# A change to a kernel

A Trainium2 kernel in raw Bass. Each change is traced through the code before it is run; then its result is given, and at the end why.

## The inputs

From the reference program:

~~~python
kernel_name = 'mk_gnn_preln_d1_gnn_r32_f8d3ec'
~~~

The reference program's inputs, by name, type and shape:

~~~text
x: float32 [50000, 128]
src: int32 [25000]
dst: int32 [25000]
L0_gnn_W1_0: float32 [256, 128]
L0_gnn_b1_0: float32 [128]
L0_gnn_W2_0: float32 [128, 128]
L0_gnn_b2_0: float32 [128]
L0_gnn_ln_g0: float32 [128]
L0_gnn_ln_b0: float32 [128]
L0_gnn_W1_1: float32 [256, 128]
L0_gnn_b1_1: float32 [128]
L0_gnn_W2_1: float32 [128, 128]
L0_gnn_b2_1: float32 [128]
L0_gnn_ln_g1: float32 [128]
L0_gnn_ln_b1: float32 [128]
~~~

## The kernel

This version passes the check below. Parts that the changes do not touch are left out, as marked.

~~~python
from contextlib import ExitStack
import concourse.bass as bass
from concourse import mybir
F32 = mybir.dt.float32
BF16 = mybir.dt.bfloat16
I32 = mybir.dt.int32
ALU = mybir.AluOpType
ACT = mybir.ActivationFunctionType
AX = mybir.AxisListType
P = 128
EPS = 1e-5
SLOPE = 0.01
HALO = 8
WIDE = P + 2 * HALO
K = 4
# ... lines 16 to 25 stand in the diff
def build(nc, x, src, dst, weights, out):
    N, D = x.shape
    E = src.shape[0]
    NODE_TILES = -(-N // P)
    ROW = 2 * P
    PAIRS = -(-E // ROW)
    EDGE_TILES = 2 * PAIRS
    NPAD = -(-N // (4 * P)) * 4 * P
    SUM_TILES = NPAD // P + 1
    GROUPS = EDGE_TILES // K
    assert EDGE_TILES % K == 0
    COLS = K * P
    SLOTS = GROUPS * COLS
    SPAN = HALO + ROW + HALO
    NODE_GROUPS = NPAD // COLS
# ... lines 41 to 49 left out
    dst_dram = nc.dram_tensor("dst_lines", [EDGE_TILES, WIDE], F32, kind="Internal").ap()
    count_dram = nc.dram_tensor("counts", [SLOTS], BF16, kind="Internal").ap()
    b_dram = nc.dram_tensor("b_rows", [SLOTS + P, D + 1], F32, kind="Internal").ap()
    starts_dram = nc.dram_tensor("starts", [STARTS], I32, kind="Internal").ap()
    with ExitStack() as ctx:
        def sb(name, shape, dt=F32):
            return ctx.enter_context(nc.sbuf_tensor(name, shape, dt))
# ... lines 57 to 60 left out
        e_h1T = sb("e_h1T", [P, GROUPS, COLS])
# ... lines 62 to 70 left out
        ident = sb("ident", [P, P])
# ... lines 72 to 91 left out
        const_rows = sb("const_rows", [1, 2, D])
# ... lines 93 to 111 left out
        eps_col = sb("eps_col", [P, 1])
# ... lines 113 to 119 left out
        w1 = [sb(f"w1_{l}", [P, 2, D]) for l in range(2)]
        w1d = [sb(f"w1d_{l}", [P, D]) for l in range(2)]
        w2 = [sb(f"w2_{l}", [P, D]) for l in range(2)]
        vec_col = sb("vec_col", [P, 4])
        slope_b1 = sb("slope_b1", [P, 1])
# ... lines 125 to 129 left out
        psum = [ctx.enter_context(nc.psum_tensor(f"psum{i}", [P, K, P], F32)) for i in range(8)]
# ... lines 131 to 153 left out
        const_out = sem("const_out")
# ... lines 155 to 167 left out
        g_zero = h1_flat[:, 15 * COLS + P:15 * COLS + 2 * P]
# ... lines 169 to 171 left out
        node_out = [sem(f"node_out{k}") for k in range(3)]
        edge_vector = per_layer("edge_vector")
        edge_tensor = per_layer("edge_tensor")
        edge_in = per_layer("edge_in")
        edge_out = per_layer("edge_out")
        sums_zeroed = sem("sums_zeroed")
# ... lines 178 to 187 stand in the diff
        e_same = sb("e_same", [P, RM, K, WIDE])
        e_yT = sb("e_yT", [P, COLS])
        e_zs = sb("e_zs", [P, COLS])
        e_v = sb("e_v", [P, 2, COLS])
        e_yn = sb("e_yn", [P, K, D])
        e_rows = sb("e_rows", [P, RP, K, D + 1])
        w_win = sb("w_win", [P, RW, K, D + 1])
        w_rel = sb("w_rel", [P, RW, K])
        w_oh = sb("w_oh", [P, RH, K, P])
        w_out = sb("w_out", [P, RO, K, D])
        n_stats = sb("n_stats", [P, 12, 6])
# ... lines 199 to 204 left out
        n_inv = sb("n_inv", [P, 12])
        q_sum = sb("q_sum", [P, 2, K])
        q_root = sb("q_root", [P, 2, K])
        q_inv = sb("q_inv", [P, 2, K])
        n_shift = sb("n_shift", [P, 12])
        xi_in = [sem(f"xi_in{k}") for k in range(RX)]
        xj_in = [[sem(f"xj_in{l}_{k}") for k in range(RX)] for l in range(2)]
        line_in = [[sem(f"line_in{l}_{k}") for k in range(RB)] for l in range(2)]
        rows_out = [[sem(f"rows_out{l}_{k}") for k in range(RP)] for l in range(2)]
        win_in = [[sem(f"win_in{l}_{k}") for k in range(RW)] for l in range(2)]
        x_in = [sem(f"x_in{k}") for k in range(RX)]
        stored = [[sem(f"stored{l}_{k}") for k in range(RO)] for l in range(2)]
        stats_made, sums_made, gaps_made, vars_made = sem("stats_made"), sem("sums_made"), sem("gaps_made"), sem("vars_made")
        rooted, inv_made, shift_made = per_layer("rooted"), per_layer("inv_made"), sem("shift_made")
        normed, i_normed = sem("normed"), sem("i_normed")
        hj_turned, hj_copied = sem("hj_turned"), sem("hj_copied")
        z_summed, z_sloped, z_made, hid_made = per_layer("z_summed"), sem("z_sloped"), sem("z_made"), per_layer("hid_made")
        m_summed, m_made, same_made = sem("m_summed"), sem("m_made"), per_layer("same_made")
        y_summed, yT_copied = per_layer("y_summed"), per_layer("yT_copied")
        y_turned, y_normed = sem("y_turned"), sem("y_normed")
        n_turned, scaled, leaked = sem("n_turned"), sem("scaled"), sem("leaked")
        rows_summed, rows_made, last_set = sem("rows_summed"), per_layer("rows_made"), sem("last_set")
        count_in = [[sem(f"count_in{l}_{k}") for k in range(RC)] for l in range(2)]
        m_finished, squared = sem("m_finished"), sem("squared")
        nodes_sloped, nodes_raised = sem("nodes_sloped"), sem("nodes_raised")
        rel_made, oh_made = per_layer("rel_made"), per_layer("oh_made")
        placed, nodes_made = per_layer("placed"), sem("nodes_made")
        hi_turned, hi_copied = sem("hi_turned"), sem("hi_copied")
        b_h, b_z, b_m, b_e, b_f, b_p = psum[0], psum[1], psum[2], psum[5], psum[6], psum[7]
        b_y = (psum[3], psum[4])
        def flat(bank):
            return bank[:, :, :].rearrange("p a b -> p (a b)")
# ... lines 237 to 277 left out
        def scalar_general(act):
            act.wait_ge(weights_made, 1)
            for k in range(3):
                with act.Fori(0, NODE_TILES) as n:
                    act.wait_ge(node_vector[k], NODE_V[k] * n + 2)
                    nc.scalar.activation(g_root[:, 0:1], g_mean[:, 1:2], ACT.Sqrt,
                                         bias=eps_col[:, 0:1]).then_inc(node_root[k], 1)
# ... lines 285 to 347 left out
        def tensor_general(pe):
            for l in range(2):
                with pe.Fori(0, EDGE_TILES) as t:
# ... lines 351 to 353 left out
                    nc.tensor.transpose(psum[0][:, 0, :], g_key[:, :], ident[:, :]).then_inc(edge_tensor[l], 1)
                    pe.wait_ge(edge_in[l], 48 * t + 48)
                    for c in range(2):
                        last = nc.tensor.transpose(psum[1][:, c, :], g_rows[:, c, :], ident[:, :])
                    last.then_inc(edge_tensor[l], 1)
                    after(8)
                    nc.tensor.matmul(psum[2][:, 0, :], g_hT[:, 0, :], w1d[l][:, :], start=True, stop=False)
                    nc.tensor.matmul(psum[2][:, 0, :], g_hT[:, 1, :], w1[l][:, 1, :], start=False,
                                     stop=True).then_inc(edge_tensor[l], 1)
                    after(10)
                    nc.tensor.transpose(psum[3][:, 0, :], g_hid[:, 1, :], ident[:, :]).then_inc(edge_tensor[l], 1)
                    after(11)
                    nc.tensor.matmul(psum[4][:, 0, :], g_hidT[:, :], w2[l][:, :], start=True,
                                     stop=True).then_inc(edge_tensor[l], 1)
# ... lines 368 to 375 stand in the diff
            return g // ring + 1
        def need(eng, semaphore, count):
            if count > 0:
                eng.wait_ge(semaphore, count)
        def load_nodes(eng, to, w, signal):
            first = w * COLS
            if first + COLS <= N:
                eng.dma_start(to[:, :, :], x[first:first + COLS, :].rearrange("(j p) d -> p j d", p=P)).then_inc(signal, 16)
            else:
                whole = (N - first) // P
                for j in range(whole):
                    eng.dma_start(to[:, j, :], x[first + j * P:first + (j + 1) * P, :]).then_inc(signal, 16)
                eng.dma_start(to[0:N % P, whole, :], x[N - N % P:N, :]).then_inc(signal, 16)
# ... lines 389 to 391 left out
        def store_nodes(eng, l, w):
            first, signal, rows = w * COLS, stored[l][w % RO], w_out[:, w % RO, :, :]
            if l == 0 or first + COLS <= N:
                eng.dma_start((h_dram[1], out)[l][first:first + COLS, :].rearrange("(j p) d -> p j d", p=P), rows).then_inc(signal, 16)
            else:
                whole = (N - first) // P
                eng.dma_start(out[first:first + whole * P, :].rearrange("(j p) d -> p j d", p=P), rows[:, 0:whole, :]).then_inc(signal, 16)
                eng.dma_start(out[N - N % P:N, :], rows[0:N % P, whole, :]).then_inc(signal, 16)
        def all_stored(l, slot):
            return 16 * len(range(slot, NODE_GROUPS, RO)) + (16 if l == 1 and slot == (NODE_GROUPS - 1) % RO else 0)
        def windows(u):
# ... lines 403 to 454 stand in the diff
            if l == 0:
                need(pool, normed, g - RX + 1)
                need(pool, i_normed, g - RX + 1)
                for k in range(K):
                    pool.indirect_dma_start(e_x[:, slot, 0, k, :], None, table,
                                            bass.IndirectOffsetOnAxis(dst_idx[:, g * K + k:g * K + k + 1], 0)).then_inc(xi_in[slot], 16)
            else:
                need(pool, z_made, g - RX + 1)
                if g < RX:
                    pool.wait_ge(normed, GROUPS)
            for k in range(K):
                pool.indirect_dma_start(e_x[:, slot, 1, k, :], None, table,
                                        bass.IndirectOffsetOnAxis(src_cols[:, g * K + k:g * K + k + 1], 0)).then_inc(xj_in[l][slot], 16)
        def pool_fast(pool):
            for g in range(RX, GROUPS):
                gather(pool, 0, g)
            for slot in range(RO):
                pool.wait_ge(stored[0][slot], all_stored(0, slot))
# ... lines 473 to 483 stand in the diff
            return lo, hi
        norms = [s for s in range(STEPS[0]) if columns(s)[0] < columns(s)[1]]
        def scalar_fast(act):
            def take_nodes(w):
                act.wait_ge(placed[0], w + 1)
                if w >= RO:
                    act.wait_ge(stored[0][w % RO], 16 * uses(w - RO, RO))
                nc.scalar.activation(w_out[:, w % RO, :, :], b_p[:, :, :], ACT.Copy).then_inc(nodes_made, 1)
            def raise_nodes(w):
                act.wait_ge(placed[1], w + 1)
                act.wait_ge(nodes_made, NODE_GROUPS + max(w - 1, 0))
                nc.scalar.activation(e_v[:, w % 2, :], flat(b_p), ACT.Copy).then_inc(nodes_sloped, 1)
            def mark_last(l, r):
                if r >= RP:
                    act.wait_ge(rows_out[l][r % RP], 16 * uses(r - RP, RP))
                elif l == 1:
# ... lines 500 to 524 stand in the diff
                    act.wait_ge(vars_made, c + 1)
# ... lines 526 to 531 stand in the diff
                    for k in range(K):
# ... lines 533 to 582 stand in the diff
            def one_hot(l, w):
                dve.wait_ge(win_in[l][w % RW], 64 * uses(w, RW))
                need(dve, placed[l], w - RH + 1)
                if l == 1 and w < RH:
                    dve.wait_ge(placed[0], NODE_GROUPS)
                nc.vector.tensor_scalar(w_rel[0:W, w % RW, :], w_win[0:W, w % RW, :, D], group_neg[0:W, w:w + 1], None,
                                        ALU.add).then_inc(rel_made[l], 1)
                dve.wait_ge(rel_made[l], w + 1)
                nc.vector.tensor_tensor(w_oh[0:W, w % RH, :, :], node_iota[0:W, :, :],
                                        w_rel[0:W, w % RW, :].unsqueeze(2).to_broadcast([W, K, P]), ALU.is_equal).then_inc(oh_made[l], 1)
            def same(l, m):
                dve.wait_ge(line_in[l][m % RB], 16 * uses(m, RB))
                need(dve, y_summed[l], m - RM + 1)
                if l == 1 and m < RM:
                    dve.wait_ge(y_summed[0], GROUPS)
                nc.vector.tensor_tensor(e_same[:, m % RM, :, :], e_line[:, m % RB, :, :],
# ... lines 599 to 621 stand in the diff
                    for c in range(2):
# ... lines 623 to 628 stand in the diff
                    nc.vector.tensor_tensor(n_gap[:, lo:hi], n_stats[:, lo:hi, 1], n_stats[:, lo:hi, 4], ALU.subtract)
                    nc.vector.tensor_tensor(n_sum[:, lo:hi], n_stats[:, lo:hi, 1], n_stats[:, lo:hi, 4], ALU.add)
                    nc.vector.tensor_tensor(n_part[:, lo:hi], n_stats[:, lo:hi, 2], n_stats[:, lo:hi, 5], ALU.add).then_inc(sums_made, 1)
                    dve.wait_ge(sums_made, c + 1)
                    nc.vector.scalar_tensor_tensor(n_gap2[:, lo:hi], n_gap[:, lo:hi], D / 4.0, n_gap[:, lo:hi], ALU.mult,
                                                   ALU.mult).then_inc(gaps_made, 1)
# ... lines 635 to 647 stand in the diff
                    nc.vector.scalar_tensor_tensor(n_shift[:, lo:hi], n_sum[:, lo:hi], -0.5, n_inv[:, lo:hi], ALU.mult,
# ... lines 649 to 673 stand in the diff
                    dve.wait_ge(inv_made[1], n + 1)
                    dve.wait_ge(last_set, n + 1)
                    for k in range(K):
# ... lines 677 to 697 stand in the diff
                if l == 0:
                    need(pe, nodes_made, w)
                else:
                    need(pe, nodes_sloped, w)
                    if w == 0:
                        pe.wait_ge(nodes_made, NODE_GROUPS)
                        pe.wait_ge(const_out, 32)
                for j in range(K):
                    last = nc.tensor.matmul(b_p[:, j, :], w_oh[0:W + 1, w % RH, j, :], w_win[0:W + 1, w % RW, j, 0:D], start=True,
                                            stop=True)
                last.then_inc(placed[l], 1)
            def sum_same(l, y, made):
                def add_same(g, k, lo, hi, bank, at, stop):
                    return nc.tensor.matmul(flat(b_y[bank % 2])[:, at:at + hi - lo], e_m[:, g % RM, k, :], e_same[:, g % RM, k, lo:hi],
                                            start=False, stop=stop)
                need(pe, yT_copied[l], y - 1)
                if l == 1 and y < 2:
                    pe.wait_ge(yT_copied[0], GROUPS)
                if l == 0:
                    pe.wait_ge(count_in[0][y % RC], 16 * uses(y, RC))
                    nc.tensor.matmul(flat(b_y[y % 2]), bias_rows[:, 0, :], e_count[:, y % RC, :], start=True, stop=False)
                else:
                    nc.tensor.matmul(flat(b_y[y % 2]), zero_row[0:1, 0:P], zero_row[0:1, :], start=True, stop=False)
                pe.wait_ge(made, y + 1)
                pe.wait_ge(same_made[l], y + 1)
                if y:
                    add_same(y, 0, 0, HALO, y - 1, COLS - HALO, True).then_inc(y_summed[l], 1)
                add_same(y, 0, HALO, WIDE, y, 0, False)
                if y:
                    add_same(y - 1, K - 1, WIDE - HALO, WIDE, y, 0, False)
                for k in range(1, K - 1):
                    add_same(y, k, 0, WIDE, y, k * P - HALO, False)
                last = add_same(y, K - 1, 0, WIDE - HALO, y, (K - 1) * P - HALO, y == GROUPS - 1)
# ... lines 731 to 759 stand in the diff
                    for k in range(K):
                        last = nc.tensor.transpose(b_f[:, k, :], e_yn[:, k, :], ident[:, :])
                    last.then_inc(n_turned, 1)
                if active(t):
                    pe.wait_ge(yT_copied[0], t + 1)
                    need(pe, y_normed, t)
# ... lines 766 to 786 stand in the diff
                        pe.wait_ge(hi_copied, GROUPS)
                        pe.wait_ge(leaked, GROUPS)
# ... lines 789 to 796 stand in the diff
                    need(pe, rows_made[1], t)
                    if t == 0:
                        pe.wait_ge(y_normed, GROUPS)
                    pe.wait_ge(count_in[1][t % RC], 16 * uses(t, RC))
                    for k in range(K):
                        nc.tensor.matmul(b_e[:, k, :], e_count[:, t % RC, k * P:k * P + P], bias_rows[:, 1, :], start=True, stop=False)
                        if k == 0:
# ... lines 804 to 809 stand in the diff
        @block.sync
        def _(sp):
            sp.wait_ge(masks_made, MASKS)
            full, rest = E // ROW, E % ROW
            for c, a in enumerate((src, dst)):
                sp.dma_start(edge_rows[0:full, c, HALO:HALO + ROW],
                             a[0:full * ROW].rearrange("(p c) -> p c", c=ROW)).then_inc(edges_loaded, 16)
                sp.dma_start(edge_rows[full:PAIRS, c, HALO:HALO + rest],
                             a[full * ROW:E].rearrange("(p c) -> p c", p=1)).then_inc(edges_loaded, 16)
# ... lines 819 to 1064 left out
~~~

## The check

Each version is built for the chip and then run in the instruction-level simulator with its race detector on. The run must end, and the outputs must be finite and agree with the reference within bounds. A version can fail by a data race, a semaphore race, a deadlock, NaN or inf, wrong values, a read of memory that it has not written, or a refusal by the build. The simulator fills memory that was never written with NaN and refuses most reads of bytes that still belong to an earlier tile.

## Change 1, to the kernel above

~~~diff
--- before.py
+++ after.py
@@ -16,10 +16,10 @@
 RX = 4
 RM = 3
 RB = 3
-RW = 4
+RW = 6
 RO = 3
 RC = 3
-RH = 2
+RH = 4
 RP = 3
 W = 112
 PARTS = 3
@@ -178,10 +178,12 @@
         NODE_V = [5, 7, 8]
         EDGE_V, EDGE_T = 13, 6
         e_x = sb("e_x", [P, RX, 2, K, D])
-        e_n = sb("e_n", [P, 2, 2, K, D])
-        e_hT = sb("e_hT", [P, 2, 2, COLS])
-        e_hidT = sb("e_hidT", [P, 2, COLS])
-        z_rows = e_hidT[:, :, :].rearrange("p a (k d) -> p a k d", k=K)
+        e_n = sb("e_n", [P, 2, K, D])
+        e_hT = sb("e_hT", [P, 2, COLS])
+        e_hidT = sb("e_hidT", [P, COLS])
+        z_rows = e_hidT[:, :].rearrange("p (k d) -> p k d", k=K)
+        t_ring = [e_n[:, c, :, :] for c in range(2)] + [e_hT[:, c, :].rearrange("p (k d) -> p k d", k=K) for c in range(2)]
+        RT = 4
         e_m = sb("e_m", [P, RM, K, D])
         e_count = sb("e_count", [PARTS, RC, COLS], BF16)
         e_line = sb("e_line", [P, RB, K, WIDE])
@@ -368,8 +370,9 @@
                     after(12)
                     nc.tensor.matmul(psum[5][:, 0, :], g_same[:, 0, :], g_msg[:, 0, :], start=True,
                                      stop=True).then_inc(edge_tensor[l], 1)
-        R0, R1 = 6, 3
-        STEPS = (GROUPS + R0 + 3, GROUPS + R1 + 3)
+        R0, R1 = 6, 4
+        LINE_AHEAD = 0
+        STEPS = (GROUPS + R0 + 4, GROUPS + R1 + 5)
         def active(g):
             return 0 <= g < GROUPS
         def uses(g, ring):
@@ -403,52 +406,72 @@
             return range(2 * u, 2 * u + 2) if active(u) else ()
         def sp_fast(sp):
             starts = [sp.alloc_register(f"start_{j}") for j in range(K)]
-            for l in range(2):
-                lag = (R0, R1)[l]
-                for s in range(-2, STEPS[l] + 1):
-                    b, q, r = s + (1, 2)[l], s - (1, 0)[l], s - lag
-                    u = r - 1
-                    if active(b):
-                        need(sp, same_made[l], b - RB + 1)
-                        if l == 1 and b < RB:
-                            sp.wait_ge(same_made[0], GROUPS)
-                        sp.dma_start(e_line[:, b % RB, :, :].rearrange("p k c -> p (k c)"),
-                                     dst_dram[b * K:(b + 1) * K, :].rearrange("k c -> (k c)").partition_broadcast(P)).then_inc(line_in[l][b % RB], 16)
-                    if active(q):
-                        need(sp, (y_summed[0], m_finished)[l], q - RC + 1)
-                        if l == 1 and q < RC:
-                            sp.wait_ge(y_summed[0], GROUPS)
-                        sp.dma_start(e_count[:, q % RC, :], count_dram[q * COLS:(q + 1) * COLS].partition_broadcast(PARTS)).then_inc(count_in[l][q % RC], 16)
-                    for w in windows(u - 3):
-                        sp.wait_ge((nodes_made, nodes_raised)[l], w + 1)
-                        store_nodes(sp, l, w)
-                    if l == 1 and s == -2:
+            def load_line(l, b):
+                need(sp, same_made[l], b - RB + 1)
+                if l == 1 and b < RB:
+                    sp.wait_ge(same_made[0], GROUPS)
+                sp.dma_start(e_line[:, b % RB, :, :].rearrange("p k c -> p (k c)"),
+                             dst_dram[b * K:(b + 1) * K, :].rearrange("k c -> (k c)").partition_broadcast(P)).then_inc(line_in[l][b % RB], 16)
+            def load_count(l, q):
+                if q >= RC:
+                    if l == 0:
+                        sp.wait_ge(y_summed[0], max(q - RC, 1))
+                    else:
+                        sp.wait_ge(m_finished, q - RC + 1)
+                elif l == 1:
+                    sp.wait_ge(y_summed[0], GROUPS)
+                sp.dma_start(e_count[:, q % RC, :], count_dram[q * COLS:(q + 1) * COLS].partition_broadcast(PARTS)).then_inc(count_in[l][q % RC], 16)
+            def store_rows(l, r):
+                sp.wait_ge(rows_made[l], r + 1)
+                sp.dma_start(b_dram[r * COLS:(r + 1) * COLS, :].rearrange("(k p) d -> p k d", p=P),
+                             e_rows[:, r % RP, :, :]).then_inc(rows_out[l][r % RP], 16)
+            def load_windows(l, u):
+                last = min(u + 1, GROUPS - 1)
+                for q in range(max(last - RP + 1, 0), last + 1):
+                    sp.wait_ge(rows_out[l][q % RP], 16 * uses(q, RP))
+                for w in windows(u):
+                    need(sp, placed[l], w - RW + 1)
+                    if l == 1 and w < RW:
                         sp.wait_ge(placed[0], NODE_GROUPS)
-                        sp.dma_start(w_win[W:W + 1, :, :, 0:D].rearrange("p w k d -> p (w k) d"), const_rows[0:1, 1, :].unsqueeze(1).to_broadcast([1, RW * K, D])).then_inc(const_out, 16)
-                    if active(r):
-                        sp.wait_ge(rows_made[l], r + 1)
-                        sp.dma_start(b_dram[r * COLS:(r + 1) * COLS, :].rearrange("(k p) d -> p k d", p=P),
-                                     e_rows[:, r % RP, :, :]).then_inc(rows_out[l][r % RP], 16)
-                    for w in windows(u):
-                        last = min(u + 1, GROUPS - 1)
-                        for q in range(max(last - RP + 1, 0), last + 1):
-                            sp.wait_ge(rows_out[l][q % RP], 16 * uses(q, RP))
-                        need(sp, placed[l], w - RW + 1)
-                        if l == 1 and w < RW:
-                            sp.wait_ge(placed[0], NODE_GROUPS)
-                        sp.load(starts, start_row[0:1, w * K:(w + 1) * K])
-                        for j in range(K):
-                            at = sp.snap(starts[j], min_val=0, max_val=E)
-                            sp.dma_start(w_win[0:W, w % RW, j, :], b_dram[bass.ds(at, W), :]).then_inc(win_in[l][w % RW], 16)
-                        if l == 1:
-                            if w < RX:
-                                sp.wait_ge(i_normed, GROUPS)
-                            else:
-                                sp.wait_ge(nodes_raised, w - RX + 1)
-                            load_nodes(sp, e_x[:, w % RX, 0, :, :], w, x_in[w % RX])
-                if l == 1:
-                    for slot in range(RO):
-                        sp.wait_ge(stored[1][slot], all_stored(1, slot))
+                    sp.load(starts, start_row[0:1, w * K:(w + 1) * K])
+                    for j in range(K):
+                        at = sp.snap(starts[j], min_val=0, max_val=E)
+                        sp.dma_start(w_win[0:W, w % RW, j, :], b_dram[bass.ds(at, W), :]).then_inc(win_in[l][w % RW], 16)
+            for s in range(-2, STEPS[0] + 1):
+                if active(s + LINE_AHEAD):
+                    load_line(0, s + LINE_AHEAD)
+                if active(s - 1):
+                    load_count(0, s - 1)
+                for w in windows(s - R0 - 5):
+                    sp.wait_ge(nodes_made, w + 1)
+                    store_nodes(sp, 0, w)
+                if active(s - R0 - 2):
+                    load_windows(0, s - R0 - 2)
+                if active(s - R0):
+                    store_rows(0, s - R0)
+            for s in range(-2, STEPS[1] + 1):
+                if active(s + 2):
+                    load_line(1, s + 2)
+                if active(s - 2):
+                    load_count(1, s - 2)
+                if s == -2:
+                    sp.wait_ge(placed[0], NODE_GROUPS)
+                    sp.dma_start(w_win[W:W + 1, :, :, 0:D].rearrange("p w k d -> p (w k) d"), const_rows[0:1, 1, :].unsqueeze(1).to_broadcast([1, RW * K, D])).then_inc(const_out, 16)
+                for w in windows(s - R1 - 6):
+                    sp.wait_ge(nodes_raised, w + 1)
+                    store_nodes(sp, 1, w)
+                for w in windows(s - R1 - 4):
+                    if w < RX:
+                        sp.wait_ge(i_normed, GROUPS)
+                    else:
+                        sp.wait_ge(nodes_raised, w - RX + 1)
+                    load_nodes(sp, e_x[:, w % RX, 0, :, :], w, x_in[w % RX])
+                if active(s - R1 - 2):
+                    load_windows(1, s - R1 - 2)
+                if active(s - R1):
+                    store_rows(1, s - R1)
+            for slot in range(RO):
+                sp.wait_ge(stored[1][slot], all_stored(1, slot))
         def gather(pool, l, g):
             table = x if l == 0 else h_dram[1][0:N, :]
             slot = g % RX
@@ -473,11 +496,12 @@
             for s in range(-2, STEPS[1] + 1):
                 if active(s + 2):
                     gather(pool, 1, s + 2)
-                for w in windows(s - R1 - 4):
+                for w in windows(s - R1 - 5):
                     pool.wait_ge(nodes_made, NODE_GROUPS + w + 1)
                     pool.wait_ge(x_in[w % RX], 16 * uses(w, RX) + loads_of(w) - 16)
-                    pool.tensor_tensor(w_out[:, w % RO, :, :], w_out[:, w % RO, :, :], e_x[:, w % RX, 0, :, :],
-                                       ALU.add).then_inc(nodes_raised, 1)
+                    if w >= RO:
+                        pool.wait_ge(stored[1][w % RO], 16 * uses(w - RO, RO))
+                    pool.tensor_tensor(w_out[:, w % RO, :, :], t_ring[w % RT], e_x[:, w % RX, 0, :, :], ALU.add).then_inc(nodes_raised, 1)
         def columns(s):
             lo = 0 if active(s - 5) else 4
             hi = 12 if active(s) else 4
@@ -500,25 +524,29 @@
                     act.wait_ge(rows_out[0][r], 16 * len(range(r, GROUPS, RP)))
                 return nc.scalar.activation(e_rows[:, r % RP, :, D], last_cols[:, r * K:(r + 1) * K], ACT.Copy)
             for s in range(STEPS[0]):
-                r, t, n, m, z, u = s - R0, s - 4, s - 5, s - 2, s - 1, s - R0 - 3
-                if active(m):
-                    act.wait_ge(m_summed, m + 1)
-                    need(act, y_summed[0], m - RM + 1)
-                    nc.scalar.activation(e_m[:, m % RM, :, :], b_m[:, :, :], ACT.Copy).then_inc(m_made, 1)
-                if active(z):
-                    act.wait_ge(z_summed[0], z + 1)
-                    need(act, hid_made[0], z)
-                    nc.scalar.activation(e_zs[:, :], flat(b_z), ACT.Identity, bias=slope_b1[:, 0:1], scale=SLOPE).then_inc(z_sloped, 1)
+                g1, g2, t, n, r, u = s - 1, s - 2, s - 4, s - 5, s - R0, s - R0 - 4
+                if active(g1):
+                    act.wait_ge(shift_made, norms.index(g1) + 1)
+                    need(act, hi_turned, g1)
+                    for k in range(K):
+                        last = nc.scalar.activation(e_n[:, 0, k, :], e_x[:, g1 % RX, 0, k, :], ACT.Identity,
+                                                    bias=n_shift[:, 4 + k:5 + k], scale=n_inv[:, 4 + k:5 + k])
+                    last.then_inc(i_normed, 1)
+                if active(g2):
+                    act.wait_ge(m_summed, g2 + 1)
+                    need(act, y_summed[0], g2 - RM + 1)
+                    nc.scalar.activation(e_m[:, g2 % RM, :, :], b_m[:, :, :], ACT.Copy).then_inc(m_made, 1)
+                if active(g1):
+                    act.wait_ge(hj_turned, g1 + 1)
+                    need(act, z_summed[0], g1)
+                    nc.scalar.activation(e_hT[:, 1, :], flat(b_h), ACT.Relu).then_inc(hj_copied, 1)
                 if active(t):
                     act.wait_ge(y_summed[0], t + 1)
                     need(act, y_turned, t)
                     nc.scalar.activation(e_yT[:, :], flat(b_y[t % 2]), ACT.Copy).then_inc(yT_copied[0], 1)
-                for w in windows(u)[0:1]:
-                    take_nodes(w)
-                if active(r):
-                    mark_last(0, r)
-                    act.wait_ge(rows_summed, r + 1)
-                    nc.scalar.activation(e_rows[:, r % RP, :, 0:D], b_f[:, :, :], ACT.Copy).then_inc(rows_made[0], 1)
+                if active(g1):
+                    act.wait_ge(hi_turned, g1 + 1)
+                    nc.scalar.activation(e_hT[:, 0, :], flat(b_h), ACT.Relu).then_inc(hi_copied, 1)
                 if s in norms:
                     lo, hi = columns(s)
                     c = norms.index(s)
@@ -526,6 +554,8 @@
                     need(act, inv_made[0], c)
                     nc.scalar.activation(n_root[:, lo:hi], n_var[:, lo:hi], ACT.Sqrt, bias=eps_col[:, 0:1],
                                          scale=1.0 / D).then_inc(rooted[0], 1)
+                for w in windows(u)[0:1]:
+                    take_nodes(w)
                 if active(n):
                     act.wait_ge(shift_made, norms.index(s) + 1)
                     need(act, n_turned, n)
@@ -533,50 +563,45 @@
                         last = nc.scalar.activation(e_yn[:, k, :], b_e[:, k, :], ACT.Identity, bias=n_shift[:, k:k + 1],
                                                     scale=n_inv[:, k:k + 1])
                     last.then_inc(y_normed, 1)
-                if active(s):
-                    act.wait_ge(shift_made, norms.index(s) + 1)
-                    need(act, hi_turned, s - 1)
-                    for k in range(K):
-                        last = nc.scalar.activation(e_n[:, s % 2, 0, k, :], e_x[:, s % RX, 0, k, :], ACT.Identity,
-                                                    bias=n_shift[:, 4 + k:5 + k], scale=n_inv[:, 4 + k:5 + k])
-                    last.then_inc(i_normed, 1)
+                if active(g1):
+                    act.wait_ge(z_summed[0], g1 + 1)
+                    need(act, hid_made[0], g1)
+                    nc.scalar.activation(e_zs[:, :], flat(b_z), ACT.Identity, bias=slope_b1[:, 0:1], scale=SLOPE).then_inc(z_sloped, 1)
+                if active(r):
+                    mark_last(0, r)
+                    act.wait_ge(rows_summed, r + 1)
+                    nc.scalar.activation(e_rows[:, r % RP, :, 0:D], b_f[:, :, :], ACT.Copy).then_inc(rows_made[0], 1)
                 if active(n):
                     act.wait_ge(n_turned, n + 1)
                     need(act, leaked, n)
                     nc.scalar.activation(e_v[:, 0, :], flat(b_f), ACT.Identity, bias=high_b[:, 0:1], scale=vec_col[:, 2:3])
                     nc.scalar.activation(e_v[:, 1, :], flat(b_f), ACT.Identity, bias=low_b[:, 0:1],
                                          scale=slope_g[:, 0:1]).then_inc(scaled, 1)
-                if active(s):
-                    act.wait_ge(hj_turned, s + 1)
-                    need(act, z_summed[0], s - 1)
-                    nc.scalar.activation(e_hT[:, s % 2, 1, :], flat(b_h), ACT.Relu).then_inc(hj_copied, 1)
-                    act.wait_ge(hi_turned, s + 1)
-                    nc.scalar.activation(e_hT[:, s % 2, 0, :], flat(b_h), ACT.Relu).then_inc(hi_copied, 1)
                 for w in windows(u)[1:2]:
                     take_nodes(w)
             for s in range(STEPS[1]):
-                t, n, u = s - 2, s - R1, s - R1 - 3
+                t, y, n, u = s - 2, s - 3, s - R1, s - R1 - 4
+                for w in windows(u)[0:1]:
+                    raise_nodes(w)
+                if active(y):
+                    act.wait_ge(m_finished, y + 1)
+                    need(act, inv_made[1], y - 1)
+                    if y == 0:
+                        act.wait_ge(n_turned, GROUPS)
+                    for k in range(K):
+                        last = nc.scalar.activation(e_yn[:, k, :], b_e[:, k, :], ACT.Square, accum_out=q_sum[:, y % 2, k:k + 1])
+                    last.then_inc(squared, 1)
                 if active(t):
                     act.wait_ge(y_summed[1], t + 1)
                     need(act, m_finished, t)
                     if t == 0:
                         act.wait_ge(y_turned, GROUPS)
                     nc.scalar.activation(e_yT[:, :], flat(b_y[t % 2]), ACT.Copy).then_inc(yT_copied[1], 1)
-                if active(n):
-                    mark_last(1, n).then_inc(last_set, 1)
-                for w in windows(u)[0:1]:
-                    raise_nodes(w)
-                if active(t):
-                    act.wait_ge(m_finished, t + 1)
-                    need(act, inv_made[1], t - 1)
-                    if t == 0:
-                        act.wait_ge(n_turned, GROUPS)
-                    for k in range(K):
-                        last = nc.scalar.activation(e_yn[:, k, :], b_e[:, k, :], ACT.Square, accum_out=q_sum[:, t % 2, k:k + 1])
-                    last.then_inc(squared, 1)
-                    act.wait_ge(squared, t + 1)
-                    nc.scalar.activation(q_root[:, t % 2, :], q_sum[:, t % 2, :], ACT.Sqrt, bias=eps_col[:, 0:1],
+                if active(y):
+                    act.wait_ge(squared, y + 1)
+                    nc.scalar.activation(q_root[:, y % 2, :], q_sum[:, y % 2, :], ACT.Sqrt, bias=eps_col[:, 0:1],
                                          scale=1.0 / D).then_inc(rooted[1], 1)
+                    mark_last(1, y).then_inc(last_set, 1)
                 for w in windows(u)[1:2]:
                     raise_nodes(w)
         def vector_fast(dve):
@@ -599,23 +624,8 @@
                                         dst_cols[:, m * K:(m + 1) * K].unsqueeze(2).to_broadcast([P, K, WIDE]),
                                         ALU.is_equal).then_inc(same_made[l], 1)
             for s in range(STEPS[0]):
-                n, m, v, z, u = s - 5, s - 2, s - R0, s - 1, s - R0 - 3
+                g1, g2, n, v, u = s - 1, s - 2, s - 5, s - R0, s - R0 - 3
                 lo, hi = columns(s)
-                if active(v):
-                    dve.wait_ge(scaled, v + 1)
-                    nc.vector.tensor_tensor(e_h1T[:, v, :], e_v[:, 0, :], e_v[:, 1, :], ALU.max).then_inc(leaked, 1)
-                for w in windows(u)[0:1]:
-                    one_hot(0, w)
-                if active(z):
-                    dve.wait_ge(z_sloped, z + 1)
-                    need(dve, m_summed, z - 1)
-                    nc.vector.scalar_tensor_tensor(e_hidT[:, z % 2, :], flat(b_z), vec_col[:, 0:1], e_zs[:, :], ALU.add,
-                                                   ALU.max).then_inc(hid_made[0], 1)
-                if active(n):
-                    dve.wait_ge(y_turned, n + 1)
-                    for k in range(K):
-                        of_y = nc.vector.bn_stats(n_stats[:, k, :], b_e[:, k, :])
-                    of_y.then_inc(stats_made, 1)
                 if active(s):
                     dve.wait_ge(xi_in[s % RX], 64 * uses(s, RX))
                     dve.wait_ge(xj_in[0][s % RX], 64 * uses(s, RX))
@@ -623,6 +633,11 @@
                         for k in range(K):
                             of_x = nc.vector.bn_stats(n_stats[:, 4 + 4 * c + k, :], e_x[:, s % RX, c, k, :])
                     of_x.then_inc(stats_made, 1)
+                if active(n):
+                    dve.wait_ge(y_turned, n + 1)
+                    for k in range(K):
+                        of_y = nc.vector.bn_stats(n_stats[:, k, :], b_e[:, k, :])
+                    of_y.then_inc(stats_made, 1)
                 if lo < hi:
                     c = norms.index(s)
                     dve.wait_ge(stats_made, min(s + 1, GROUPS) + max(n + 1, 0))
@@ -635,13 +650,16 @@
                     dve.wait_ge(gaps_made, c + 1)
                     need(dve, rooted[0], c)
                     nc.vector.tensor_tensor(n_var[:, lo:hi], n_gap2[:, lo:hi], n_part[:, lo:hi], ALU.add).then_inc(vars_made, 1)
-                if active(m):
-                    same(0, m)
+                if active(v):
+                    dve.wait_ge(scaled, v + 1)
+                    nc.vector.tensor_tensor(e_h1T[:, v, :], e_v[:, 0, :], e_v[:, 1, :], ALU.max).then_inc(leaked, 1)
+                if active(g2):
+                    same(0, g2)
                 if lo < hi:
                     dve.wait_ge(rooted[0], c + 1)
                     if active(n - 1):
                         dve.wait_ge(y_normed, n)
-                    if active(s - 1):
+                    if active(g1):
                         dve.wait_ge(i_normed, s)
                     nc.vector.reciprocal(n_inv[:, lo:hi], n_root[:, lo:hi]).then_inc(inv_made[0], 1)
                     dve.wait_ge(inv_made[0], c + 1)
@@ -649,25 +667,27 @@
                                                    ALU.mult).then_inc(shift_made, 1)
                 if active(s):
                     dve.wait_ge(shift_made, c + 1)
-                    need(dve, hj_turned, s - 1)
-                    for k in range(K):
-                        last = nc.vector.tensor_scalar(e_n[:, s % 2, 1, k, :], e_x[:, s % RX, 1, k, :], n_inv[:, 8 + k:9 + k],
+                    need(dve, hj_turned, s)
+                    for k in range(K):
+                        last = nc.vector.tensor_scalar(e_n[:, 1, k, :], e_x[:, s % RX, 1, k, :], n_inv[:, 8 + k:9 + k],
                                                        n_shift[:, 8 + k:9 + k], ALU.mult, ALU.add)
                     last.then_inc(normed, 1)
-                for w in windows(u)[1:2]:
+                for w in windows(u):
                     one_hot(0, w)
+                if active(g1):
+                    dve.wait_ge(z_sloped, g1 + 1)
+                    need(dve, m_summed, g1)
+                    nc.vector.scalar_tensor_tensor(e_hidT[:, :], flat(b_z), vec_col[:, 0:1], e_zs[:, :], ALU.add,
+                                                   ALU.max).then_inc(hid_made[0], 1)
             def leaky_nodes(w):
                 dve.wait_ge(nodes_sloped, w + 1)
-                if w >= RO:
-                    dve.wait_ge(stored[1][w % RO], 16 * uses(w - RO, RO))
-                else:
-                    dve.wait_ge(stored[0][w], all_stored(0, w))
+                need(dve, nodes_raised, w - RT + 1)
+                if w == 0:
+                    dve.wait_ge(z_summed[0], GROUPS)
                 p_all = e_v[:, w % 2, :].rearrange("p (k d) -> p k d", k=K)
-                nc.vector.scalar_tensor_tensor(w_out[:, w % RO, :, :], p_all, SLOPE, p_all, ALU.mult, ALU.max).then_inc(nodes_made, 1)
+                nc.vector.scalar_tensor_tensor(t_ring[w % RT], p_all, SLOPE, p_all, ALU.mult, ALU.max).then_inc(nodes_made, 1)
             for s in range(STEPS[1]):
-                n, u = s - R1, s - R1 - 3
-                for w in windows(u)[0:1]:
-                    one_hot(1, w)
+                n, o, u = s - R1, s - R1 - 3, s - R1 - 5
                 if active(n):
                     dve.wait_ge(rooted[1], n + 1)
                     nc.vector.reciprocal(q_inv[:, n % 2, :], q_root[:, n % 2, :]).then_inc(inv_made[1], 1)
@@ -677,21 +697,24 @@
                         last = nc.vector.scalar_tensor_tensor(e_rows[:, n % RP, k, 0:D], b_e[:, k, :], q_inv[:, n % 2, k:k + 1],
                                                               g_row[:, :], ALU.mult, ALU.mult)
                     last.then_inc(rows_made[1], 1)
-                if active(s):
-                    same(1, s)
-                for w in windows(u)[0:1]:
+                for w in windows(u):
                     leaky_nodes(w)
-                for w in windows(u)[1:2]:
-                    one_hot(1, w)
                 if active(s):
                     dve.wait_ge(z_summed[1], s + 1)
                     dve.wait_ge(xj_in[1][s % RX], 64 * uses(s, RX))
-                    nc.vector.tensor_tensor(z_rows[:, s % 2, :, :], b_h[:, :, :], e_x[:, s % RX, 1, :, :], ALU.add).then_inc(z_made, 1)
+                    need(dve, hid_made[1], s)
+                    if s == 0:
+                        dve.wait_ge(m_summed, GROUPS)
+                    nc.vector.tensor_tensor(z_rows[:, :, :], b_h[:, :, :], e_x[:, s % RX, 1, :, :], ALU.add).then_inc(z_made, 1)
                     dve.wait_ge(z_made, s + 1)
-                    nc.vector.scalar_tensor_tensor(e_m[:, s % RM, :, :], z_rows[:, s % 2, :, :], SLOPE, z_rows[:, s % 2, :, :],
+                    need(dve, y_summed[1], s - RM + 1)
+                    if s == 0:
+                        dve.wait_ge(y_summed[0], GROUPS)
+                    nc.vector.scalar_tensor_tensor(e_m[:, s % RM, :, :], z_rows[:, :, :], SLOPE, z_rows[:, :, :],
                                                    ALU.mult, ALU.max).then_inc(hid_made[1], 1)
-                for w in windows(u)[1:2]:
-                    leaky_nodes(w)
+                    same(1, s)
+                for w in windows(o):
+                    one_hot(1, w)
         def tensor_fast(pe):
             def place(l, w):
                 pe.wait_ge(oh_made[l], w + 1)
@@ -731,29 +754,42 @@
                 if y == GROUPS - 1:
                     last.then_inc(y_summed[l], 1)
             for s in range(STEPS[0]):
-                z, r, y, t, n, u = s - 1, s - R0, s - 3, s - 4, s - 5, s - R0 - 3
-                if active(z):
-                    need(pe, hid_made[0], z)
-                    pe.wait_ge(hj_copied, z + 1)
-                    nc.tensor.matmul(flat(b_z), w1[0][:, 1, :], e_hT[:, z % 2, 1, :], start=True, stop=False)
-                    pe.wait_ge(hi_copied, z + 1)
-                    nc.tensor.matmul(flat(b_z), w1d[0][:, :], e_hT[:, z % 2, 0, :], start=False, stop=True).then_inc(z_summed[0], 1)
+                g1, g2, y, t, n, r, u = s - 1, s - 2, s - 3, s - 4, s - 5, s - R0, s - R0 - 4
+                if active(g2):
+                    need(pe, m_made, g2)
+                    pe.wait_ge(hid_made[0], g2 + 1)
+                    for k in range(K):
+                        last = nc.tensor.matmul(b_m[:, k, :], e_hidT[:, k * P:k * P + P], w2[0][:, :], start=True, stop=True)
+                    last.then_inc(m_summed, 1)
+                if active(g1):
+                    pe.wait_ge(normed, g1 + 1)
+                    need(pe, hi_copied, g1)
+                    for k in range(K):
+                        last = nc.tensor.transpose(b_h[:, k, :], e_n[:, 1, k, :], ident[:, :])
+                    last.then_inc(hj_turned, 1)
                 if active(y):
                     sum_same(0, y, m_made)
+                if active(g1):
+                    pe.wait_ge(i_normed, g1 + 1)
+                    pe.wait_ge(hj_copied, g1 + 1)
+                    for k in range(K):
+                        last = nc.tensor.transpose(b_h[:, k, :], e_n[:, 0, k, :], ident[:, :])
+                    last.then_inc(hi_turned, 1)
                 for w in windows(u)[0:1]:
                     place(0, w)
+                if active(g1):
+                    need(pe, hid_made[0], g1)
+                    nc.tensor.matmul(flat(b_z), w1[0][:, 1, :], e_hT[:, 1, :], start=True, stop=False)
+                    pe.wait_ge(hi_copied, g1 + 1)
+                    nc.tensor.matmul(flat(b_z), w1d[0][:, :], e_hT[:, 0, :], start=False, stop=True).then_inc(z_summed[0], 1)
                 if active(r):
                     pe.wait_ge(leaked, r + 1)
                     need(pe, rows_made[0], r)
                     for k in range(K):
                         last = nc.tensor.matmul(b_f[:, k, :], e_h1T[:, r, k * P:k * P + P], w1[1][:, 1, :], start=True, stop=True)
                     last.then_inc(rows_summed, 1)
-                if active(z):
-                    need(pe, m_made, z)
-                    pe.wait_ge(hid_made[0], z + 1)
-                    for k in range(K):
-                        last = nc.tensor.matmul(b_m[:, k, :], e_hidT[:, z % 2, k * P:k * P + P], w2[0][:, :], start=True, stop=True)
-                    last.then_inc(m_summed, 1)
+                for w in windows(u)[1:2]:
+                    place(0, w)
                 if active(n):
                     pe.wait_ge(y_normed, n + 1)
                     need(pe, rows_made[0], n)
@@ -766,21 +802,8 @@
                     for k in range(K):
                         last = nc.tensor.transpose(b_e[:, k, :], e_yT[:, k * P:k * P + P], ident[:, :])
                     last.then_inc(y_turned, 1)
-                if active(s):
-                    pe.wait_ge(normed, s + 1)
-                    need(pe, hi_copied, s)
-                    for k in range(K):
-                        last = nc.tensor.transpose(b_h[:, k, :], e_n[:, s % 2, 1, k, :], ident[:, :])
-                    last.then_inc(hj_turned, 1)
-                    pe.wait_ge(i_normed, s + 1)
-                    pe.wait_ge(hj_copied, s + 1)
-                    for k in range(K):
-                        last = nc.tensor.transpose(b_h[:, k, :], e_n[:, s % 2, 0, k, :], ident[:, :])
-                    last.then_inc(hi_turned, 1)
-                for w in windows(u)[1:2]:
-                    place(0, w)
             for s in range(STEPS[1]):
-                y, t, u = s - 1, s - 2, s - R1 - 3
+                y, t, u = s - 1, s - 3, s - R1 - 4
                 if active(s):
                     need(pe, z_made, s)
                     if s == 0:
@@ -789,8 +812,6 @@
                     for k in range(K):
                         last = nc.tensor.matmul(b_h[:, k, :], e_h1T[:, s, k * P:k * P + P], w1d[1][:, :], start=True, stop=True)
                     last.then_inc(z_summed[1], 1)
-                if active(y):
-                    sum_same(1, y, hid_made[1])
                 for w in windows(u)[0:1]:
                     place(1, w)
                 if active(t):
@@ -804,6 +825,8 @@
                             pe.wait_ge(yT_copied[1], t + 1)
                         last = nc.tensor.matmul(b_e[:, k, :], e_yT[:, k * P:k * P + P], w2c[:, :], start=False, stop=True)
                     last.then_inc(m_finished, 1)
+                if active(y):
+                    sum_same(1, y, hid_made[1])
                 for w in windows(u)[1:2]:
                     place(1, w)
         block = ctx.enter_context(nc.Block())
~~~

### Trace

1. Hunks in order.
- RW 4→6, RH 2→4: slots of `w_win`, `w_rel`, `w_oh`, `win_in`.
- `e_n`, `e_hT` and `e_hidT` drop their two-deep dimension; `z_rows` becomes 3-D; `t_ring` aliases the halves of `e_n` and `e_hT`.
- R1=4, with new STEPS.
- `sp_fast` is rewritten into helpers; layer 0 lines load later and the count wait changes.
- Pool: adds from `t_ring` into `w_out`, with a `stored` wait.
- Scalar: layer 0 work is reordered and `i_normed` and `hj_copied` move to g1=s-1; layer 1 squares y=s-3 and marks the last column there.
- Vector: layer 0 reordered; layer 1 writes single `z_rows`, and `same` follows hid.
- - Tensor: layer 0 reordered; layer 1 has t=s-3, sums after that block, places at s-8.

2. Space, with D=128 and K=4. `e_n` 8192→4096, `e_hT` 8192→4096, `e_hidT` 4096→2048: minus 10240 bytes. `w_win` adds 2·4·129·4=4128, `w_rel` 32, `w_oh` 4096: plus 8256. The total falls by 1984 bytes.

3. Is the single `e_n` safe? Vector step s writes `e_n[:, 1]` after `need(dve, hj_turned, s)`, so group s-1 has been transposed. That transpose is in tensor step s and needs `normed` ≥ s (vector step s-1) and `hi_copied` ≥ s-1 (scalar step s-1). Scalar writes `e_n[:, 0]` after `need(act, hi_turned, g1)`. The previous reader is finished in both halves.

4. Single `e_hT`: the write of half 1 has `need(act, z_summed[0], g1)`, which covers both matmuls of group g1-1; half 0 follows on the same engine. `b_h` alternates: the hi transposes wait `hj_copied` ≥ g1+1, the next hj transposes `hi_copied` ≥ g1. For `e_hidT`, `need(dve, m_summed, g1)` orders the overwrite after the group g1-1 matmuls.

5. Could `n_inv` columns 4:8 be overwritten before the delayed i-norm? At vector step s the reciprocal waits `i_normed` ≥ s, which is group s-1. Scalar does that first in step s, waiting `shift_made` ≥ `norms.index(g1)+1` = s, made in vector step s-1. At s=GROUPS only columns 0:4 are written. No cycle here.

6. Layer 0 deadlock trace, middle s=12. Tensor: m(10) needs hid 10 (vector step 11); hj(11); sum y=9 needs `m_made` 10 and `same_made` 10 (both step 11) and `yT_copied` 8 (step 11); hi(11). Scalar: i-norm(11), m copy(10), hj copy(11), yT(8) after `y_summed` 9, hi copy(11), root 12. Vector: stats 12, y stats 7 (`y_turned` 8, tensor step 11), sums, leak 6 (`scaled` 7, scalar step 11), same(10), then rooted.
Next, tensor place(4) with `nodes_made` 4 from scalar step 11, z(11), rows r=6, place(5) after scalar's take(4), then n=7. Scalar goes take(4), y-norm 7, z_sloped 11, rows 6, scale 7, take(5). Each wait points to an earlier item, so the step finishes.
At s=0 all `need` counts are zero or below, and g1 is inactive. At the end s=GROUPS+9, u=s-10 reaches GROUPS-1, and SP, running one further, stores s-11=GROUPS-1.

7. `e_same` is suspect. `same(0, 10)` at step 12 waits `y_summed` ≥ 8, raised by the first add of sum y=8; later in that sum `add_same(y - 1, K - 1, ...)` still reads slot 7%3=1, the slot 10 will overwrite. Does something else order it? Before it, vector waits `y_turned` ≥ 8 (n=7), whose transposes are in tensor step 11, after sum y=8 there. The Trainium skill states that matmuls complete in program order, so the read has ended. For `e_m` slot 1, scalar waits `m_summed` ≥ 11, issued in tensor step 12, later still. The same question in layer 1: `same(1, s)` and the `e_m` write now follow `z_summed[1]` ≥ s+1, issued in tensor step s, after sum y=s-2 in step s-1. This too is ordered.

8. `load_count(0, q)` waits only `y_summed` ≥ max(q-3, 1). For q=9: count 6 is raised inside sum y=6, after that sum's bias matmul read `e_count[6%3]`. For q=3: count 1 comes in sum y=1, past sum 0. SP step 10 needs sum 6, in tensor step 9. In layer 1, `m_finished` ≥ q-2 covers the reader, and q<3 waits `y_summed[0]` ≥ GROUPS.

9. Lines: layer 0 loads line s at SP step s for vector step s+2, with `same_made` ≥ s-2 satisfied at vector step s-1. Windows: SP step s loads windows(s-8) after rows up to s-7, stored in step s-1; the waits on slots s-9..s-7 have exact counts because row s-6 is stored afterwards. `placed` ≥ w-5 frees six slots; `placed` ≥ w-3 frees four one-hot slots.

10. Layer 1, s=12. Tensor: z(12), place(8), m_finished t=9 needing `rows_made` 9 (group 8, vector step 12, first item) and `yT_copied` 10 (scalar step 11), sum y=11, place(9). Scalar: raise(8) needing `nodes_made` NG+7, square 9, yT(10) after `y_summed` 11, root, mark 9, raise(9). Vector: rows 8 using `rooted` 9 and `last_set` 9 from scalar step 11, leaky(6) and leaky(7), then z(12), same(12), one_hot(10), one_hot(11). Leaky(7) needs `nodes_sloped` 8, from scalar step 11. There is no cycle.
`q_root` and `q_sum` slots wait `inv_made[1]` ≥ y-1, the group two back. `mark_last(1, y)` waits for row y-3 = s-6 to be out, stored in SP step s-2.

11. `t_ring`: is layer 0 finished with those bytes? `dve.wait_ge(z_summed[0], GROUPS)` at w=0 follows the last transposes and the last reads of `e_hT` on the tensor queue. Reuse waits `nodes_raised` ≥ w-3, so Pool has read window w-4. Pool's output `w_out` waits `stored[1]` of w-3; for w<3 Pool has waited for `all_stored(0, slot)`. Pool in step 12 (windows 6, 7): w=7 needs store 4, made in SP step 12 after `nodes_raised` 5 (Pool step 11). `x_in` for 6 and 7 is issued in SP step 11. All operands are SBUF, legal on GpSimd, shapes [P,K,D].
`e_v[w % 2]` has two slots; raise(w) waits leaky(w-2).

12. `z_rows`: first use waits `m_summed` ≥ GROUPS, later ones `hid_made[1]` ≥ s. The first `e_m` write waits `y_summed[0]` ≥ GROUPS. End: s=GROUPS+8 gives vector and Pool windows(GROUPS-1), and SP at GROUPS+9 stores windows(GROUPS-1).

13. Row W of the enlarged `w_oh`, and of `w_win` in layer 0, is filled in left-out lines; `place` reads it. The printed layer 1 fill uses `RW * K`, but the rest cannot be checked here.

14. Weighing: no race, cycle or illegal operand was found. The riskiest access is vector's overwrite of `e_same` after a `y_summed` wait that alone is one read short; `dve.wait_ge(y_turned, n + 1)` closes it in layer 0 and `dve.wait_ge(z_summed[1], s + 1)` in layer 1. The remaining risk is the unseen initialisation of row W. The forecast is a pass.

Verdict before the run: it passes the check (chance of passing: 84 in 100).

### Result

The version passed the check. It also gave the right result on a Trainium2 chip.

## Why change 1 passed

A near version failed with a data race:

~~~text
RaceCondition: Single-core race (core 0)
WRITE(e_hidT) without proper synchronization with prior op READ(e_hidT) which is DVE instruction #1599, but this WRITE is only synchronized with DVE instructions through #1598.
Prior Instruction I-15921 : DVE TensorScalarPtr wait:S[y_summed0]>=49 out=[dt.float32@e_m_set:[[1536, 128], [1, 512]]] in=[dt.float32@e_hidT_set:[[512, 128], [1, 512]], 0.01, dt.float32@e_hidT_set:[[512, 128], [1, 512]]] op0=AluOpType.mult reverse0=False op1=AluOpType.max reverse1=False apply_transpose=False is_tensor_scalar_addr=False is_scalar_tensor_tensor=True is_tensor_tensor_scan=False negate_second_output=False  update:S[hid_made1]++1
[cut]
~~~

From that version to this one:

~~~diff
--- before.py
+++ after.py
@@ -703,4 +703,5 @@
                     dve.wait_ge(z_summed[1], s + 1)
                     dve.wait_ge(xj_in[1][s % RX], 64 * uses(s, RX))
+                    need(dve, hid_made[1], s)
                     if s == 0:
                         dve.wait_ge(m_summed, GROUPS)
~~~

The easiest place to break is the layer 1 write of `z_rows`, a view of `e_hidT` that shrank from two halves to one. Group s-1's `scalar_tensor_tensor` reads the bytes that group s's `tensor_tensor` overwrites, both on the Vector engine. `need(dve, hid_made[1], s)` waits for that read's increment.

The near version lacks only this line. Its message names READ(`e_hidT`), DVE #1599, with the later write synchronized only through #1598. The reader waits `S[y_summed0]>=49` and increments `hid_made1`. That wait stands under `if s == 0`, so the reader is group 0's and the writer is likely group 1's. The message does not print the writer. Likely #1598 is group 0's `z_rows` write: tensor waits `need(pe, z_made, s)` before raising `z_summed[1]`, which Vector awaits.

In the kernel before the change, slot `s % 2` put the last reader at group s-2. `sum_same(1, y, hid_made[1])` in tensor step s-1 waited for that read before `z_summed[1]` could reach s+1. With one buffer this chain is one group short.

The deciding rule comes from the message: on the Vector engine the checker wants a wait or an explicit drain even between a read and a later write. The skill page measures only same-engine read-after-write without a semaphore, and no chip run of the near version is shown, so its effect there is not known.

The trace in hindsight. The forecast was right. Step 12 decided it: "later ones `hid_made[1]` ≥ s" is exactly the wait that the near version lacks. It gave that one clause and did not say that the older chain stops at group s-2. Step 14 called the `e_same` overwrite the riskiest access instead; the closure in step 7 holds on recount (`y_summed` ≥ 8, slot 1, `y_turned` ≥ 8). 

Step 13 rested on left-out lines for row W of `w_oh` and of layer 0 `w_win`; the pass settles that doubt for the simulator, and the separate chip run gave the right result.

To carry over. When a two-slot buffer becomes one slot, recount each wait before its overwrite: the previous group's last read must now be covered, by a wait or an explicit drain even where reader and writer share the Vector engine.
